# A change to a kernel

A Trainium2 kernel in raw Bass. Each change is traced through the code before it is run; then its result is given, and at the end why.

## The inputs

From the reference program:

~~~python
kernel_name = 'mk_adj_preln_d2_adj_r2_505a44'
~~~

The reference program's inputs, by name, type and shape:

~~~text
x: float32 [4096, 256]
adj: float32 [4096, 4096]
L0_gnn_weight: float32 [256, 256]
L0_gnn_bias: float32 [256]
L0_gnn_node_w: float32 [256, 1]
L0_gnn_edge_w: float32 [256, 256]
L1_gnn_W: float32 [256, 256]
~~~

## The kernel

This version passes the check below. Parts that the changes do not touch are left out, as marked.

~~~python
from contextlib import ExitStack
import concourse.bass as bass
from concourse import mybir
P = 128
ALU = mybir.AluOpType
# ... lines 6 to 11 stand in the diff
RADD = bass.bass_isa.ReduceOp.add
LN_EPS = 1e-5
EPS = 1e-10
# ... lines 15 to 20 stand in the diff
    NG = NB // GB
    KD = D // P
    DY = D + 1
# ... lines 24 to 29 stand in the diff
    rows = lambda t: t.rearrange("(b p) d -> p b d", p=P)
    x_r, out_r, th_r, ty_r = rows(x), rows(out), rows(table_h), rows(table_y)
    with ExitStack() as ctx:
        def sb(name, shape, dt=F32):
            return ctx.enter_context(nc.sbuf_tensor(name, shape, dt))
        def sem(name):
            return ctx.enter_context(nc.semaphore(name))
        bank = [ctx.enter_context(nc.psum_tensor(f"bank{i}", [P, CH], F32)) for i in range(8)]
        ident = sb("ident", [P, P])
        rhs_g = sb("rhs_g", [P, KD, DY])
        w0 = sb("w0", [P, KD, D])
        w1 = sb("w1", [P, KD, D])
        bias_bc = sb("bias_bc", [P, D])
        eps_t = sb("eps_t", [P, 1])
        GXW = 3 * D // 2
        gx = sb("gx", [P, NB, GXW])
        gx_b = gx[:, :, :].rearrange("p b c -> p (b c)").bitcast(BF16).rearrange("p (b c) -> p b c", b=NB)
        x1 = gx[:, :, 0:D]
        logit = sb("logit", [P, NB])
        natt = sb("natt", [P, NB])
# ... lines 50 to 64 stand in the diff
                n *= s
            words = n if dt == F32 else (n + 1) // 2
            v = work[:, off:off + words]
            if dt != F32:
                v = v.bitcast(dt)
            if len(shape) == 2:
                v = v.rearrange("p (a b) -> p a b", a=shape[0])
            if len(shape) == 3:
                v = v.rearrange("p (a b c) -> p a b c", a=shape[0], b=shape[1])
            return v, off + words
        bar = sem("bar")
        bars = {}
        def barrier(eng):
            n = bars.get(eng, 0) + 1
            bars[eng] = n
            eng.drain().then_inc(bar, 1)
            eng.wait_ge(bar, 5 * n)
        def skewed(eng, a, b, b_first=False):
# ... lines 83 to 99 left out
        grp = lambda g: bass.ds(g * GB, GB) if not isinstance(g, int) else slice(g * GB, g * GB + GB)
        at = lambda b, n=1: bass.ds(b, n) if not isinstance(b, int) else slice(b, b + n)
# ... lines 102 to 150 left out
        def front_product(t, f, rhs, n, g, k):
            t.wait_ge(f.hT, g + 2)
            t.wait_ge(f.prod_used, g + 1)
            for b in range(GB):
                for c in range(KD):
# ... lines 156 to 162 stand in the diff
        s_w = sem("s_w")
# ... lines 164 to 176 left out
        hn, o = arena(0, NB, D)
        hnT, o = arena(o, KD, N)
        em, o = arena(o, N)
        ad, o = arena(o, N)
        pt, o = arena(o, 2, CH)
        stg, o = arena(o, D)
        gf, o = arena(o, D)
        gT, o = arena(o, KD, P)
        xr, o = arena(o, D)
# ... lines 186 to 192 stand in the diff
        def ga_sp(e):
            e.dma_start(hn, th_r).then_inc(A["hn"], 16)
            with e.Fori(0, NB) as i:
                e.wait_ge(A["done"], i + 1)
                e.dma_start(ad, adj[bass.ds(i * P, P), :]).then_inc(A["adj"], 16)
                e.dma_start(xr, x[bass.ds(i * P, P), :]).then_inc(A["x"], 16)
            e.wait_ge(A["done"], NB + 1)
        def ga_dve(d):
            d.sem_inc(A["done"], 1)
            d.sem_inc(A["masked"], 2)
            d.wait_ge(A["hn"], 16)
            with d.Fori(0, NB) as t:
                d.wait_ge(A["stage_free"], t + 1)
                d.tensor_copy(stg, hn[:, bass.ds(t, 1), :])
                d.drain().then_inc(A["staged"], 1)
            with d.Fori(0, NB) as i:
                gb = gx_b[:, bass.ds(i, 1), :]
                d.tensor_tensor(gf, gb[:, :, 0:D], gb[:, :, D:2 * D], ALU.add)
                d.drain()
                d.tensor_tensor(gf, gf, gb[:, :, 2 * D:3 * D], ALU.add)
                d.drain().then_inc(A["g"], 1)
                d.wait_ge(A["adj"], 16 * (i + 1))
                d.tensor_scalar(em, ad, 0.0, NEG_BIG, ALU.is_le, ALU.mult)
                d.drain()
                for c in range(NCH):
                    d.wait_ge(A["scores"], NCH * i + c + 1)
                    d.tensor_tensor(em[:, c * CH:(c + 1) * CH], em[:, c * CH:(c + 1) * CH],
                                    bank[c % 2][:, :], ALU.add).then_inc(A["masked"], 1)
# ... lines 221 to 237 left out
        def ga_pe(t):
            t.sem_inc(A["stage_free"], 1)
            with t.Fori(0, NB) as i:
                t.wait_ge(A["staged"], i + 1)
                t.wait_ge(A["setTc"], i + 1)
                for c in range(KD):
                    last = t.transpose(bank[2][:, c * P:(c + 1) * P], stg[:, c * P:(c + 1) * P], ident[:, :])
                t.drain().then_inc(A["stage_free"], 1)
                t.sem_inc(A["setT"], 1)
            t.wait_ge(A["setTc"], NB + 1)
            with t.Fori(0, NB) as i:
                t.wait_ge(A["g"], i + 1)
                for c in range(KD):
                    last = t.transpose(bank[2][:, c * P:(c + 1) * P], gf[:, c * P:(c + 1) * P], ident[:, :])
                last.then_inc(A["gT"], 1)
                t.wait_ge(A["gTc"], i + 1)
                for c in range(NCH):
                    t.wait_ge(A["masked"], NCH * i + c + 1)
                    for k in range(KD):
                        last = t.matmul(bank[c % 2][:, :], gT[:, k, :], hnT[:, k, c * CH:(c + 1) * CH],
# ... lines 258 to 260 left out
                def add_chunk(c):
                    t.wait_ge(A["ptc"], NCH * i + c + 1)
                    for q in range(TPC):
                        n = c * TPC + q
                        last = t.matmul(bank[5][:, 0:D], pt[:, c % 2, q * P:(q + 1) * P], hn[:, n, :],
# ... lines 266 to 284 left out
        def ga_act(a):
            a.sem_inc(A["setTc"], 1)
            with a.Fori(0, NB) as t:
                a.wait_ge(A["setT"], t + 1)
                for c in range(KD):
                    a.activation(hnT[:, c, bass.ds(t * P, P)], bank[2][:, c * P:(c + 1) * P], ACT.Copy)
                a.drain().then_inc(A["setTc"], 1)
            with a.Fori(0, NB) as i:
                a.wait_ge(A["gT"], i + 1)
                a.activation(gT.rearrange("p a b -> p (a b)"), bank[2][:, 0:D], ACT.Copy).then_inc(A["gTc"], 1)
                a.wait_ge(A["max"], i + 1)
                a.activation(em, em, ACT.Exp, bias=sc[:, 1:2], accum_out=sc[:, 2:3]).then_inc(A["exp"], 1)
                for c in range(NCH):
                    a.wait_ge(A["pt"], NCH * i + c + 1)
                    a.activation(pt[:, c % 2, :], bank[3 + c % 2][:, :], ACT.Copy).then_inc(A["ptc"], 1)
                a.wait_ge(A["agg"], i + 1)
# ... lines 301 to 313 stand in the diff
        s_asked = sem("s_asked")
# ... lines 315 to 325 left out
        def then(d, ins):
            d.drain()
# ... lines 328 to 344 left out
        S1, S2, XN, MN, ATH, Z, TH, R, Q, GAM, GR, GM1, T1, T2, T3 = (cs(k) for k in range(15))
        def mobius_dve(d):
# ... lines 347 to 363 left out
            then(d, d.tensor_scalar(GM1, GAM, 1.0, None, ALU.subtract))
        def mobius_act(a):
            answer(a, XN, S1, ACT.Sqrt)
# ... lines 367 to 379 stand in the diff
                e.wait_ge(M["t"], NCH * (i + 1))
                e.wait_ge(M["alpha"], i + 1)
                e.dma_start(ad2, adj[bass.ds(i * P, P), :]).then_inc(M["adj"], 16)
        def gm_pe(t):
# ... lines 384 to 404 left out
        def gm_act(a):
            a.sem_inc(M["nomc"], 1)
            with a.Fori(0, NB) as i:
                for c in range(NCH):
                    a.wait_ge(M["t"], NCH * (i + 1) + c + 1)
                    a.activation(at2[:, c % 2, :], bank[3 + c % 2][:, :], ACT.Copy).then_inc(M["tc"], 1)
                a.wait_ge(M["nom"], i + 1)
                a.activation(nom[:, bass.ds(i, 1), :], bank[5][:, 0:DY], ACT.Copy)
                a.activation(fs[:, 0, :], bank[5][:, 0:D], ACT.Square, accum_out=S0[:, bass.ds(i, 1)])
                a.drain().then_inc(M["nomc"], 1)
        def gm_dve(d):
            d.sem_inc(M["alpha"], 1)
# ... lines 417 to 422 stand in the diff
            then(d, d.tensor_scalar(U1, den, 0.0, None, ALU.is_ge))
            then(d, d.tensor_scalar(U1, U1, 2.0, -1.0, ALU.mult, ALU.add))
            then(d, d.tensor_tensor(DN, den, U1, ALU.mult))
# ... lines 426 to 473 left out
        def _(e):
# ... lines 475 to 479 left out
            def load(g, k):
                e.wait_ge(f0.x_used, g + 1)
                e.dma_start(xs[:, k, :, :], x_r[:, grp(g), :]).then_inc(f0.x_in[k], 16)
            def store(g, k):
                e.wait_ge(f0.h, GB * (g + 1))
                e.dma_start(th_r[:, grp(g), :], hs[:, k, :, :]).then_inc(s_th, 16)
# ... lines 486 to 495 stand in the diff
                e.dma_start(ty_r[:, grp(g), :], ys[:, k, :, :]).then_inc(s_tyo[k], 16)
            for g in range(NG):
                store_y(g, g % 2)
# ... lines 499 to 505 stand in the diff
                e.dma_start(out_r[:, grp(g), :], x1[:, grp(g), :]).then_inc(s_out, 16)
            e.wait_ge(s_out, 16 * NG)
        @block.gpsimd
# ... lines 509 to 519 stand in the diff
                    p.wait_ge(s_rest, GB * g + b + 1)
                    p.tensor_copy(gx_b[:, blk, D:2 * D], res[:, k, b, :])
# ... lines 522 to 530 left out
            p.partition_all_reduce(cs(1)[:, 0:1], cs(0)[:, 0:1], P, RMAX)
            p.drain().then_inc(s_all, 1)
# ... lines 533 to 540 stand in the diff
            a.wait_ge(s_ident, 1)
            def norm(g, k):
# ... lines 543 to 548 left out
                for b in range(GB):
                    a.activation(hs[:, k, b, :], xs[:, k, b, :], ACT.Relu, bias=nmr[:, b:b + 1],
                                 scale=rstd[:, b:b + 1]).then_inc(f0.h, 1)
                a.drain().then_inc(f0.x_used, 1)
            def hi(g, k):
                for b in range(GB):
                    a.wait_ge(f0.prod, GB * (g + 2) + b + 1)
                    a.activation(gx_b[:, at(g * GB + b), 0:D], bank[2 + b][:, 0:D], ACT.Copy).then_inc(s_hi, 1)
            skewed(a, norm, hi)
            a.wait_ge(s_negmax, 1)
# ... lines 559 to 565 stand in the diff
                a.wait_ge(f1.h, GB * (g + 1))
                for b in range(GB):
                    a.activation(fs[:, 0, :], hs[:, k, b, :], ACT.Square, accum_out=S1[:, at(g * GB + b)])
                    a.drain()
            def mx_out(g, k):
# ... lines 571 to 575 left out
                a.sem_inc(f1.prod_used, 1)
            a.sem_inc(f1.prod_used, 1)
            skewed(a, norm1, mx_out)
# ... lines 579 to 584 stand in the diff
                for b in range(GB):
                    n = g * GB + b
                    a.activation(ys[:, g % 2, b, 0:D], mx[:, n, :], ACT.Copy, scale=GR[:, n:n + 1])
# ... lines 588 to 594 stand in the diff
            for n in range(NB):
                a.activation(nom[:, n, 0:D], nom[:, n, 0:D], ACT.Relu, scale=FF[:, n:n + 1])
# ... lines 597 to 601 left out
        def _(t):
# ... lines 603 to 607 left out
            for r in range(KD):
                for c in range(KD):
                    last = t.transpose(bank[6][:, (c * KD + r) * P:(c * KD + r + 1) * P],
# ... lines 611 to 613 left out
            for r in range(KD):
                for c in range(KD):
                    last = t.matmul(bank[7][:, r * D:(r + 1) * D], ewT[:, c, r * P:(r + 1) * P], ewT[:, c, :],
                                    start=(c == 0), stop=(c == KD - 1))
            last.then_inc(s_eet, 1)
            t.wait_ge(s_eet, 2)
# ... lines 620 to 631 stand in the diff
            d.wait_ge(s_ewT, 1)
            d.tensor_copy(ewT.rearrange("p a b -> p (a b)"), bank[6][:, :])
# ... lines 634 to 661 left out
            d.reciprocal(cs(1)[:, 3:4], cs(1)[:, 2:3])
# ... lines 663 to 669 stand in the diff
                front_hT(d, f1, g, k)
            with d.Fori(0, NG // 2) as j:
                first1(2 * j, 0)
                first1(2 * j + 1, 1)
            d.wait_ge(s_sq, 1)
# ... lines 675 to 681 stand in the diff
            d.wait_ge(s_us, 1)
# ... lines 683 to 701 left out
~~~

## The check

Each version is built for the chip and then run in the instruction-level simulator with its race detector on. The run must end, and the outputs must be finite and agree with the reference within bounds. A version can fail by a data race, a semaphore race, a deadlock, NaN or inf, wrong values, a read of memory that it has not written, or a refusal by the build. The simulator fills memory that was never written with NaN and refuses most reads of bytes that still belong to an earlier tile.

## Change 1, to the kernel above

~~~diff
--- before.py
+++ after.py
@@ -6,6 +6,7 @@
 ACT = mybir.ActivationFunctionType
 F32 = mybir.dt.float32
 BF16 = mybir.dt.bfloat16
+F16 = mybir.dt.float16
 I32 = mybir.dt.int32
 AX = mybir.AxisListType.X
 RMAX = bass.bass_isa.ReduceOp.max
@@ -15,6 +16,8 @@
 CLIP = 1.0 - 1e-7
 NEG_BIG = -9000000000000000.0
 GB = 4
+SLOTS = 16
+TILES = 5
 def gnn_program(nc, x, adj, weight, bias, node_w, edge_w, W1, out):
     N, D = x.shape
     NB = N // P
@@ -24,6 +27,14 @@
     DYP = DY + 3
     CH = 512
     NCH = N // CH
+    WORK = 29800
+    KEY = 256
+    BITS = N // KEY
+    UNITS = 2
+    UW = N // UNITS
+    GT = GB * TILES
+    EW = TILES * P
+    MASK = -(1 << 23)
     TPC = CH // P
     table_h = nc.dram_tensor("table_h", [N, D], F32, kind="Internal").ap()
     table_y = nc.dram_tensor("table_y", [N, DYP], F32, kind="Internal").ap()
@@ -50,15 +61,17 @@
         alpha = sb("alpha", [P, NB])
         col = sb("col", [P, 24, NB])
         cs = lambda k: col[:, k, :]
-        xs = sb("xs", [P, 2, GB, D])
-        hs = sb("hs", [P, 2, GB, D])
-        hT = sb("hT", [P, 2, GB, KD, P])
+        front = sb("front", [P, 3, 2 * GB * D])
+        xs = front[:, 0, :].rearrange("p (k b d) -> p k b d", k=2, b=GB)
+        hs = front[:, 1, :].rearrange("p (k b d) -> p k b d", k=2, b=GB)
+        hT = front[:, 2, :].rearrange("p (k b c n) -> p k b c n", k=2, b=GB, c=KD)
         stats = sb("stats", [P, GB, 6])
         mv = sb("mv", [P, GB, 2])
         std = sb("std", [P, GB])
         rstd = sb("rstd", [P, GB])
         nmr = sb("nmr", [P, GB])
-        work = sb("work", [P, 28000])
+        fs = sb("fs", [P, 2, D])
+        work = sb("work", [P, WORK])
         def arena(off, *shape, dt=F32):
             n = 1
             for s in shape:
@@ -156,7 +169,7 @@
                     last = t.matmul(bank[2 + b][:, 0:n], hT[:, k, b, c, :], rhs[:, c, 0:n],
                                     start=(c == 0), stop=(c == KD - 1))
                 last.then_inc(f.prod, 1)
-        ew, o = arena(0, KD, D)
+        ew, o = arena(2 * N, KD, D)
         ewT, o = arena(o, KD, D)
         res, o = arena(o, 2, GB, D)
         nw, o = arena(o, KD)
@@ -186,7 +199,7 @@
         ag, o = arena(o, D)
         agT, o = arena(o, KD, P)
         sc, o = arena(o, 8)
-        assert o <= 28000, o
+        assert o <= WORK, o
         A = {n: sem("ga_" + n) for n in (
             "hn", "staged", "stage_free", "setT", "setTc", "adj", "x", "done", "g", "gT", "gTc", "scores",
             "masked", "max", "exp", "weights", "pt", "ptc", "agg", "aggc", "aggT", "aggTc", "proj")}
@@ -301,13 +314,450 @@
                 a.activation(ag, bank[5][:, 0:D], ACT.Copy).then_inc(A["aggc"], 1)
                 a.wait_ge(A["aggT"], i + 1)
                 a.activation(agT.rearrange("p a b -> p (a b)"), bank[6][:, 0:D], ACT.Copy).then_inc(A["aggTc"], 1)
+        adu, o = arena(0, 2, UNITS, UW)
+        abf, o = arena(o, UNITS, UW, dt=BF16)
+        gat, o = arena(o, 2 * GT, D)
+        gat = gat.rearrange("p (k n) d -> p k n d", k=2)
+        key, o = arena(o, 2, KEY)
+        wid, o = arena(o, BITS, P, dt=BF16)
+        idb = wid[:, 0, :]
+        upper, o = arena(o, P, dt=BF16)
+        iow, o = arena(o, EW, dt=F16)
+        iok, o = arena(o, KEY)
+        posc, o = arena(o, TILES)
+        t16, o = arena(o, 2, GB, SLOTS)
+        ia, o = arena(o, GB, SLOTS)
+        ib, o = arena(o, GB, SLOTS)
+        wf, o = arena(o, GB, SLOTS)
+        cf, o = arena(o, GB, SLOTS)
+        tp, o = arena(o, GB, SLOTS)
+        r1, o = arena(o, GB, SLOTS)
+        e32, o = arena(o, GB, 2 * SLOTS)
+        s16, o = arena(o, GB, SLOTS)
+        nv, o = arena(o, 2, GB)
+        nvb, o = arena(o, GB, dt=BF16)
+        cnt, o = arena(o, 2, GB, UNITS)
+        ends, o = arena(o, 2, GB)
+        vt, o = arena(o, GB, 2 * SLOTS + 2, dt=F16)
+        oh, o = arena(o, 2 * GT, SLOTS)
+        oh = oh.rearrange("p (k n) s -> p k n s", k=2)
+        rr, o = arena(o, GT)
+        jt, o = arena(o, GT, SLOTS)
+        jj, o = arena(o, GT)
+        ixf, o = arena(o, 2, GT)
+        ee, o = arena(o, 2, GT)
+        e3, o = arena(o, GT, 4, dt=BF16)
+        ohe, o = arena(o, GT * 3, SLOTS, dt=BF16)
+        ohe = ohe.rearrange("p (n q) s -> p n q s", q=3)
+        es, o = arena(o, GB, SLOTS)
+        sm, o = arena(o, 6, GB)
+        pr, o = arena(o, 2, GB, SLOTS)
+        p3, o = arena(o, GB * 3, SLOTS, dt=BF16)
+        p3 = p3.rearrange("p (b q) s -> p b q s", q=3)
+        pe_, o = arena(o, GT)
+        aT, o = arena(o, 2, KD, P)
+        ot, o = arena(o, GT, P, dt=BF16)
+        am1, o = arena(o, EW, dt=BF16)
+        assert o <= WORK, o
+        xr2 = xs
+        flat = front[:, :, :].rearrange("p a n -> p (a n)")
+        am = flat[:, 2 * GB * D:2 * GB * D + GB * EW].bitcast(BF16).rearrange("p (k b e) -> p k b e", k=2, b=GB)
+        otp = flat[:, 2 * GB * D + GB * EW:2 * GB * D + GB * EW + 2 * EW].rearrange("p (k q n) -> p k q n", k=2, q=TILES)
+        junk = fs[:, :, :]
+        idx = sb("idx", [P, NB * TILES], I32)
+        first_e = sb("first_e", [P, NB])
+        last_e = sb("last_e", [P, NB])
+        bad = sb("bad", [P, NB])
+        badc = sb("badc", [P, 2])
+        pdum = sb("pdum", [P, 1])
+        flag = sb("flag", [P, 1], I32)
+        t6b = bank[6][:, :].bitcast(BF16)
+        L = {n: sem("fa_" + n) for n in (
+            "conv",
+            "pack",
+            "key",
+            "nv",
+            "start",
+            "m",
+            "v",
+            "idx",
+            "x",
+            "xb",
+            "ott",
+            "otc",
+            "exp_g",
+            "dot",
+            "ohe",
+            "es",
+            "smax",
+            "pexp",
+            "p3",
+            "pb",
+            "otp",
+            "agg",
+            "aggc",
+            "proj",
+            "x1",
+            "flag1")}
+        L["adj"] = [[sem(f"fa_adj{n}{h}") for h in range(UNITS)] for n in range(2)]
+        L["gat"] = [[sem(f"fa_gat{k}{b}") for b in range(GB)] for k in range(2)]
+        def fast_constants(p):
+            p.iota(iow, pattern=[[1, EW]], base=0, channel_multiplier=0, allow_small_or_imprecise_dtypes=True)
+            p.iota(iok, pattern=[[1, KEY]], base=0, channel_multiplier=0, allow_small_or_imprecise_dtypes=True)
+            p.iota(posc, pattern=[[P, TILES]], base=0, channel_multiplier=1, allow_small_or_imprecise_dtypes=True)
+            p.memset(wid, 0.0)
+            p.memset(upper, 1.0)
+            p.memset(bad[:, :], 0.0)
+            p.drain()
+            for m in range(BITS):
+                p.affine_select(out=wid[:, m, :], in_=wid[:, m, :], compare_op=ALU.not_equal, fill=float(1 << m),
+                                base=0, pattern=[[-1, P]], channel_multiplier=1)
+            p.affine_select(out=upper, in_=upper, compare_op=ALU.is_gt, fill=0.0, base=0, pattern=[[1, P]],
+                            channel_multiplier=-1)
+            p.drain()
+        def staged(eng, body):
+            body((0, 0), None, None)
+            body((1, 1), (0, 0), None)
+            with eng.Fori(0, (NG - 2) // 2) as j:
+                for k in (0, 1):
+                    g = 2 * j + k
+                    body((g + 2, k), (g + 1, 1 - k), (g, k))
+            body(None, (NG - 1, 1), (NG - 2, 0))
+            body(None, None, (NG - 1, 1))
+        def fast_load(e):
+            with e.Fori(0, (NB - 2) // 2) as j:
+                for n in range(2):
+                    for h in range(UNITS):
+                        e.wait_ge(L["conv"], 2 * UNITS * j + UNITS * n + h + 1)
+                        e.dma_start(adu[:, n, h, :], adj[bass.ds((2 * j + 2 + n) * P, P), h * UW:(h + 1) * UW]) \
+                            .then_inc(L["adj"][n][h], 16)
+        def fast_act(a):
+            a.sem_inc(L["otc"], 1)
+            a.sem_inc(L["aggc"], GB)
+            def body(wd, ls, at_):
+                for b in range(GB):
+                    if wd:
+                        g, k = wd
+                        for h in range(UNITS):
+                            a.wait_ge(L["adj"][b % 2][h], 16 * (2 * g + b // 2 + 1))
+                            a.wait_ge(L["pack"], UNITS * GB * g + UNITS * b + h + 1)
+                            a.activation(abf[:, h, :], adu[:, b % 2, h, :], ACT.Copy,
+                                         accum_out=cnt[:, k, b, h:h + 1]).then_inc(L["conv"], 1)
+                    if at_:
+                        g, k = at_
+                        if b == 0:
+                            a.wait_ge(L["otp"], GB * g + GB)
+                        a.wait_ge(L["ott"], GB * g + b + 1)
+                        a.activation(ot[:, b * TILES:(b + 1) * TILES, :],
+                                     t6b[:, 0:EW].rearrange("p (q n) -> p q n", q=TILES),
+                                     ACT.Copy).then_inc(L["otc"], 1)
+                if at_:
+                    g, k = at_
+                    a.wait_ge(L["smax"], g + 1)
+                    a.activation(pr[:, 0, :, :], es, ACT.Exp).then_inc(L["pexp"], 1)
+                    for b in range(GB):
+                        a.wait_ge(L["agg"], GB * g + b + 9)
+                        a.wait_ge(L["proj"], GB * g + b + 1)
+                        a.activation(aT[:, b % 2, :, :].rearrange("p c n -> p (c n)"), bank[4 + b % 2][:, 0:D],
+                                     ACT.Copy).then_inc(L["aggc"], 1)
+            staged(a, body)
+        def fast_pool(p):
+            def body(wd, ls, at_):
+                if ls:
+                    g, k = ls
+                    p.wait_ge(L["x1"], GB * g + GB)
+                    p.dma_start(xr2[:, k, :, :], x_r[:, grp(g), :]).then_inc(L["x"], 16)
+                    p.wait_ge(L["agg"], GB * g + GB)
+                    p.wait_ge(L["idx"], g + 1)
+                    p.tensor_copy(pdum[:, 0:1], eps_t[:, :])
+                    for n in range(GT):
+                        p.indirect_dma_start(gat[:, k, n, :], None, table_h,
+                                             bass.IndirectOffsetOnAxis(ix[:, k, n:n + 1], 0)) \
+                            .then_inc(L["gat"][k][n // TILES], 16)
+                    p.wait_ge(L["x"], 16 * (g + 1))
+                    for b in range(GB):
+                        p.tensor_tensor(xr2[:, k, b, :], xr2[:, k, b, :], bias_bc[:, :], ALU.add)
+                    p.drain().then_inc(L["xb"], 1)
+            staged(p, body)
+        ix = ixf.bitcast(I32)
+        def fast_flag(p):
+            p.wait_ge(L["flag1"], 1)
+            p.partition_all_reduce(badc[:, 1:2], badc[:, 0:1], P, RMAX)
+            p.drain()
+            p.tensor_copy(flag[:, :], badc[:, 1:2])
+            p.drain()
+        def general_if(eng, general=None, fast=None):
+            f = eng.value_load(flag[0:1, 0:1], min_val=0, max_val=1)
+            with eng.If(f > 0):
+                if general:
+                    general(eng)
+                eng.nop()
+            with eng.Else():
+                if fast:
+                    fast(eng)
+                eng.nop()
+        def fast_pe(t):
+            t.sem_inc(L["pack"], UNITS)
+            t.sem_inc(L["agg"], 2 * GB)
+            t.sem_inc(L["proj"], 2)
+            def body(wd, ls, at_):
+                for b in range(GB):
+                    if at_:
+                        g, k = at_
+                        t.wait_ge(L["otc"], GB * g + b + 1)
+                        for q in range(TILES):
+                            last = t.transpose(t6b[:, q * P:(q + 1) * P], am[:, k, b, q * P:(q + 1) * P], idb)
+                        last.then_inc(L["ott"], 1)
+                        if b == 0:
+                            t.wait_ge(L["aggc"], GB * g + GB)
+                        for q in range(TILES):
+                            n = b * TILES + q
+                            t.wait_ge(L["dot"], GT * g + n + 1)
+                            for c in range(3):
+                                last = t.matmul(bank[4 + n % 2][:, 0:D], am[:, k, b, q * P:(q + 1) * P],
+                                                gx_b[:, at(g * GB + b), c * D:(c + 1) * D],
+                                                start=(c == 0), stop=(c == 2))
+                            last.then_inc(L["exp_g"], 1)
+                    if wd:
+                        g, k = wd
+                        t.wait_ge(L["key"], GB * g + b + 1)
+                        for h in range(UNITS):
+                            t.wait_ge(L["conv"], UNITS * GB * g + UNITS * b + h + 1)
+                            for m in range(BITS // UNITS):
+                                mm = h * BITS // UNITS + m
+                                last = t.matmul(bank[b % 2][:, 0:KEY], wid[:, mm, :],
+                                                abf[:, h, m * KEY:(m + 1) * KEY],
+                                                start=(mm == 0), stop=(mm == BITS - 1))
+                            last.then_inc(L["pack"], 1)
+                if ls:
+                    g, k = ls
+                    t.wait_ge(L["nv"], g + 1)
+                    t.wait_ge(L["x1"], GB * g + GB)
+                    t.matmul(bank[7][:, 0:GB], upper, nvb, start=True, stop=True).then_inc(L["start"], 1)
+                    for b in range(GB):
+                        t.wait_ge(L["m"], GB * g + b + 1)
+                        for q in range(TILES):
+                            last = t.matmul(bank[2 + b // 2][:, ((b % 2) * TILES + q) * 33:
+                                                             ((b % 2) * TILES + q) * 33 + 33],
+                                            am[:, k, b, q * P:(q + 1) * P], vt[:, b, 0:33], start=True, stop=True)
+                        if b % 2:
+                            last.then_inc(L["v"], 1)
+                if at_:
+                    g, k = at_
+                    t.wait_ge(L["ohe"], g + 1)
+                    t.wait_ge(L["otc"], GB * g + GB + 1)
+                    t.wait_ge(L["x1"], GB * g + 2 * GB)
+                    for b in range(GB):
+                        for q in range(TILES):
+                            n = b * TILES + q
+                            last = t.matmul(bank[7][:, b * 48:b * 48 + 48], ot[:, n, :],
+                                            ohe[:, n, :, :].rearrange("p q s -> p (q s)"),
+                                            start=(q == 0), stop=(q == TILES - 1))
+                    last.then_inc(L["es"], 1)
+                    t.wait_ge(L["p3"], g + 1)
+                    if ls:
+                        t.wait_ge(L["idx"], g + 2)
+                    for b in range(GB):
+                        for q in range(TILES):
+                            n = (b % 2) * TILES + q
+                            last = t.matmul(bank[2 + b // 2][:, n * 48:n * 48 + 48], am[:, k, b, q * P:(q + 1) * P],
+                                            p3[:, b, :, :].rearrange("p q s -> p (q s)"), start=True, stop=True)
+                        if b % 2:
+                            last.then_inc(L["pb"], 1)
+                    def proj(b):
+                        t.wait_ge(L["aggc"], GB * g + GB + b + 1)
+                        t.wait_ge(L["x1"], GB * g + 2 * GB + b)
+                        for c in range(KD):
+                            last = t.matmul(bank[7][:, 0:D], aT[:, b % 2, c, :], w0[:, c, :],
+                                            start=(c == 0), stop=(c == KD - 1))
+                        last.then_inc(L["proj"], 1)
+                    for b in range(GB):
+                        t.wait_ge(L["gat"][k][b], 8 * TILES * (g - k) + 16 * TILES)
+                        t.wait_ge(L["otp"], GB * g + GB + b + 1)
+                        if b >= 2:
+                            t.wait_ge(L["aggc"], GB * g + b + 3)
+                        for c in range(KD):
+                            for q in range(TILES):
+                                last = t.matmul(bank[4 + b % 2][:, c * P:(c + 1) * P],
+                                                gat[:, k, b * TILES + q, c * P:(c + 1) * P], otp[:, b % 2, q, :],
+                                                start=(q == 0), stop=(q == TILES - 1))
+                        last.then_inc(L["agg"], 1)
+                        if b:
+                            proj(b - 1)
+                    proj(GB - 1)
+            staged(t, body)
+        def fast_dve(d):
+            d.sem_inc(L["key"], 2)
+            d.sem_inc(L["dot"], 2)
+            d.sem_inc(L["otp"], GB)
+            d.sem_inc(L["x1"], 2 * GB)
+            bc = lambda v, shape, axis: v.unsqueeze(axis).broadcast_to(shape)
+            def keys(g, k, pair):
+                bs = (2 * pair, 2 * pair + 1)
+                for b in bs:
+                    d.wait_ge(L["pack"], UNITS * GB * g + UNITS * (b + 1) + UNITS)
+                    d.scalar_tensor_tensor(key[:, b % 2, :], bank[b % 2][:, 0:KEY], float(KEY), iok, ALU.mult,
+                                           ALU.add).then_inc(L["key"], 1)
+                d.drain()
+                for b in bs:
+                    d.max(t16[:, k, b, 0:8], key[:, b % 2, :])
+                d.drain()
+                for b in bs:
+                    d.match_replace(key[:, b % 2, :], t16[:, k, b, 0:8], key[:, b % 2, :], -1.0)
+                d.drain()
+                for b in bs:
+                    d.max(t16[:, k, b, 8:16], key[:, b % 2, :])
+                d.drain()
+            def edge_list(g, k):
+                ti, tw = ia.bitcast(I32), ib.bitcast(I32)
+                then(d, d.tensor_copy(ti, t16[:, k, :, :]))
+                then(d, d.tensor_scalar(tw, ti, 8, None, ALU.logical_shift_right))
+                then(d, d.tensor_scalar(ti, ti, KEY - 1, None, ALU.bitwise_and))
+                d.tensor_copy(wf, tw)
+                then(d, d.tensor_copy(cf, ti))
+                then(d, d.tensor_scalar(tp.bitcast(I32), wf.bitcast(I32), MASK, None, ALU.bitwise_and))
+                d.tensor_tensor(r1, wf, tp, ALU.subtract)
+                then(d, d.scalar_tensor_tensor(e32[:, :, 0:SLOTS], tp, float(KEY), cf, ALU.mult, ALU.add))
+                then(d, d.tensor_scalar(tp.bitcast(I32), r1.bitcast(I32), MASK, None, ALU.bitwise_and))
+                then(d, d.scalar_tensor_tensor(e32[:, :, SLOTS:], tp, float(KEY), cf, ALU.mult, ALU.add))
+                for b in range(GB):
+                    d.max(s16[:, b, 0:8], e32[:, b, :])
+                d.drain()
+                for b in range(GB):
+                    d.match_replace(e32[:, b, :], s16[:, b, 0:8], e32[:, b, :], -1.0)
+                d.drain()
+                for b in range(GB):
+                    d.max(s16[:, b, 8:16], e32[:, b, :])
+                d.drain()
+                d.tensor_scalar(wf, s16, float(KEY), None, ALU.is_ge)
+                then(d, d.tensor_copy(ti, s16))
+                d.tensor_reduce(nv[:, k, :], wf, AX, ALU.add)
+                then(d, d.tensor_scalar(tw, ti, 8, None, ALU.logical_shift_right))
+                d.tensor_copy(nvb, nv[:, k, :])
+                d.drain().then_inc(L["nv"], 1)
+                then(d, d.tensor_scalar(ti, ti, KEY - 1, None, ALU.bitwise_and))
+                then(d, d.tensor_copy(tp, tw))
+                d.tensor_copy(vt[:, :, SLOTS:2 * SLOTS], ti)
+                then(d, d.tensor_scalar(tw, tp.bitcast(I32), 23, None, ALU.logical_shift_right))
+                d.tensor_copy(vt[:, :, 0:SLOTS], tw)
+                then(d, d.tensor_reduce(alpha[:, grp(g)], cnt[:, k, :, :], AX, ALU.add))
+                d.tensor_tensor(sm[:, 5, :], alpha[:, grp(g)], nv[:, k, :], ALU.not_equal)
+                d.wait_ge(L["start"], g + 1)
+                then(d, d.tensor_copy(ends[:, 0, :], bank[7][:, 0:GB]))
+                d.tensor_copy(vt[:, :, 2 * SLOTS:2 * SLOTS + 1].rearrange("p b o -> p (b o)"), ends[:, 0, :])
+                then(d, d.tensor_tensor(ends[:, 1, :], ends[:, 0, :], nv[:, k, :], ALU.add))
+                d.tensor_copy(first_e[:, grp(g)], ends[:, 0, :])
+                d.tensor_copy(last_e[:, grp(g)], ends[:, 1, :])
+                d.scalar_tensor_tensor(bad[:, grp(g)], ends[:, 1, :], float(EW), sm[:, 5, :], ALU.is_gt, ALU.max)
+                for b in range(GB):
+                    then(d, d.tensor_scalar(am1, iow, ends[:, 1, b:b + 1], None, ALU.is_lt))
+                    d.scalar_tensor_tensor(am[:, k, b, :], iow, ends[:, 0, b:b + 1], am1, ALU.is_ge, ALU.mult)
+                    d.drain().then_inc(L["m"], 1)
+                for v in range(2):
+                    half = slice(v * GT // 2, (v + 1) * GT // 2)
+                    sel = bank[2 + v][:, 0:33 * GT // 2].rearrange("p (n s) -> p n s", s=33)
+                    d.wait_ge(L["v"], 2 * g + v + 1)
+                    d.tensor_tensor(rr[:, half].rearrange("p (b q) -> p b q", q=TILES), bc(posc, [P, 2, TILES], 1),
+                                    sel[:, :, 32].rearrange("p (b q) -> p b q", q=TILES), ALU.subtract)
+                    d.tensor_copy(jt[:, half, :], sel[:, :, SLOTS:2 * SLOTS])
+                    d.drain()
+                    d.scalar_tensor_tensor(jt[:, half, :], sel[:, :, 0:SLOTS], float(KEY), jt[:, half, :], ALU.mult,
+                                           ALU.add)
+                then(d, d.tensor_tensor(oh[:, k, :, :], bc(iok[:, 0:SLOTS], [P, GT, SLOTS], 1),
+                                        bc(rr, [P, GT, SLOTS], 2), ALU.is_equal))
+                then(d, d.tensor_tensor(jt, jt, oh[:, k, :, :], ALU.mult))
+                then(d, d.tensor_reduce(jj, jt, AX, ALU.add))
+                then(d, d.tensor_scalar(jj, jj, float(127 * KEY + N - 1), float(127 * KEY), ALU.min, ALU.subtract))
+                then(d, d.tensor_scalar(ix[:, k, :], jj, 0.0, None, ALU.max))
+                d.tensor_copy(idx[:, bass.ds(g * GT, GT) if not isinstance(g, int) else slice(g * GT, g * GT + GT)],
+                              ix[:, k, :])
+                d.drain().then_inc(L["idx"], 1)
+            def dots(g, k, b):
+                d.wait_ge(L["gat"][k][b], 8 * TILES * (g - k) + 16 * TILES)
+                for q in range(TILES):
+                    n = b * TILES + q
+                    d.wait_ge(L["exp_g"], GT * g + n + 1)
+                    d.tensor_tensor_reduce(out=junk[:, n % 2, :], in0=gat[:, k, n, :], in1=bank[4 + n % 2][:, 0:D],
+                                           scale=1.0, scalar=0.0, op0=ALU.mult, op1=ALU.add,
+                                           accum_out=ee[:, 0, n:n + 1]).then_inc(L["dot"], 1)
+            def scores(g, k):
+                d.drain()
+                e = ee[:, 0, :]
+                r = ee[:, 1, :]
+                then(d, d.tensor_copy(e3[:, :, 0], e))
+                then(d, d.tensor_tensor(r, e, e3[:, :, 0], ALU.subtract))
+                then(d, d.tensor_copy(e3[:, :, 1], r))
+                then(d, d.tensor_tensor(e3[:, :, 2], r, e3[:, :, 1], ALU.subtract))
+                d.tensor_tensor(ohe, bc(oh[:, k, :, :], [P, GT, 3, SLOTS], 2),
+                                bc(e3[:, :, 0:3], [P, GT, 3, SLOTS], 3), ALU.mult)
+                d.drain().then_inc(L["ohe"], 1)
+                sp = bank[7][:, 0:GB * 48].rearrange("p (b q s) -> p b q s", b=GB, q=3)
+                then(d, d.tensor_tensor(pr[:, 1, :, :], bc(iok[:, 0:SLOTS], [P, GB, SLOTS], 1),
+                                        bc(nv[:, k, :], [P, GB, SLOTS], 2), ALU.is_ge))
+                d.wait_ge(L["es"], g + 1)
+                then(d, d.scalar_tensor_tensor(es, pr[:, 1, :, :], -1e30, sp[:, :, 2, :], ALU.mult, ALU.add))
+                then(d, d.tensor_tensor(es, es, sp[:, :, 1, :], ALU.add))
+                then(d, d.tensor_tensor(es, es, sp[:, :, 0, :], ALU.add))
+                then(d, d.tensor_reduce(sm[:, 0, :], es, AX, ALU.max))
+                d.tensor_tensor(es, es, bc(sm[:, 0, :], [P, GB, SLOTS], 2), ALU.subtract)
+                d.drain().then_inc(L["smax"], 1)
+                d.wait_ge(L["pexp"], g + 1)
+                pf, pq = pr[:, 0, :, :], pr[:, 1, :, :]
+                d.tensor_reduce(sm[:, 1, :], pf, AX, ALU.add)
+                then(d, d.tensor_copy(p3[:, :, 0, :], pf))
+                then(d, d.tensor_tensor(pq, pf, p3[:, :, 0, :], ALU.subtract))
+                then(d, d.tensor_copy(p3[:, :, 1, :], pq))
+                d.tensor_tensor(p3[:, :, 2, :], pq, p3[:, :, 1, :], ALU.subtract)
+                d.drain().then_inc(L["p3"], 1)
+                then(d, d.reciprocal(sm[:, 2, :], sm[:, 1, :]))
+                d.tensor_tensor(sm[:, 3, :], sm[:, 2, :], natt[:, grp(g)], ALU.mult)
+                for v in range(2):
+                    half = slice(v * GT // 2, (v + 1) * GT // 2)
+                    sel = bank[2 + v][:, 0:48 * GT // 2].rearrange("p (n q s) -> p n q s", q=3, s=SLOTS)
+                    d.wait_ge(L["pb"], 2 * g + v + 1)
+                    then(d, d.tensor_tensor(jt[:, half, :], sel[:, :, 2, :], oh[:, k, half, :], ALU.mult))
+                    for q in (1, 0):
+                        then(d, d.tensor_tensor(pbt, sel[:, :, q, :], oh[:, k, half, :], ALU.mult))
+                        then(d, d.tensor_tensor(jt[:, half, :], jt[:, half, :], pbt, ALU.add))
+                then(d, d.tensor_reduce(pe_, jt, AX, ALU.add))
+                for b in range(GB):
+                    d.wait_ge(L["agg"], GB * g + b + 7)
+                    for q in range(TILES):
+                        n = b * TILES + q
+                        d.tensor_scalar(otp[:, b % 2, q, :], ot[:, n, :], pe_[:, n:n + 1], None, ALU.mult)
+                    d.drain().then_inc(L["otp"], 1)
+                    if b:
+                        new_x(g, k, b - 1)
+                new_x(g, k, GB - 1)
+            def new_x(g, k, b):
+                d.wait_ge(L["xb"], g + 1)
+                d.wait_ge(L["proj"], GB * g + b + 3)
+                d.scalar_tensor_tensor(x1[:, at(g * GB + b), :], bank[7][:, 0:D], sm[:, 3, b:b + 1],
+                                       xr2[:, k, b, :], ALU.mult, ALU.add).then_inc(L["x1"], 1)
+            def body(wd, ls, at_):
+                for pair in range(2):
+                    if at_:
+                        dots(*at_, 2 * pair)
+                        dots(*at_, 2 * pair + 1)
+                    if wd:
+                        keys(*wd, pair)
+                if ls:
+                    edge_list(*ls)
+                if at_:
+                    scores(*at_)
+            staged(d, body)
+            d.drain()
+            then(d, d.tensor_reduce(badc[:, 0:1], bad[:, :], AX, ALU.max))
+            d.drain().then_inc(L["flag1"], 1)
+        pbt = junk[:, :, :].rearrange("p a b -> p (a b)")[:, 0:GT // 2 * SLOTS].rearrange("p (n s) -> p n s", s=SLOTS)
         mx, o = arena(0, NB, D)
         ys, o = arena(o, 2, GB, DYP)
-        assert o <= 28000
+        assert o <= WORK, o
         s_mx = sem("s_mx")
         s_sq = sem("s_sq")
         s_ys = sem("s_ys")
         s_gm = sem("s_gm")
+        s_ysz = sem("s_ysz")
         s_tyo = [sem("s_tyo0"), sem("s_tyo1")]
         s_cc = sem("s_cc")
         s_cd = sem("s_cd")
@@ -367,13 +817,12 @@
             answer(a, MN, S2, ACT.Sqrt)
             answer(a, ATH, T2, ACT.Ln)
             answer(a, TH, Z, ACT.Tanh)
-        yr, o = arena(0, NB, DYP)
-        nom, o = arena(o, NB, DY)
+        nom, nom_end = arena(0, NB, DY)
+        yr, o = arena(nom_end, NB, DYP)
         ad2, o = arena(o, N)
         at2, o = arena(o, 2, CH)
-        assert o <= 28000, o
+        assert o <= WORK, o
         M = {n: sem("gm_" + n) for n in ("y", "adj", "adj_used", "t", "tc", "nom", "nomc", "alpha")}
-        fs = sb("fs", [P, 2, D])
         def gm_sp(e):
             e.dma_start(yr, ty_r).then_inc(M["y"], 16)
             with e.Fori(0, NB) as i:
@@ -417,6 +866,96 @@
             with d.Fori(0, NB) as i:
                 d.wait_ge(M["adj"], 16 * (i + 1))
                 d.tensor_reduce(alpha[:, bass.ds(i, 1)], ad2, AX, ALU.add).then_inc(M["alpha"], 1)
+        assert nom_end <= WORK
+        gt2, o = arena(nom_end, 2 * GT, DYP)
+        gt2 = gt2.rearrange("p (k n) d -> p k n d", k=2)
+        otf, o = arena(o, 2 * TILES, P)
+        otf = otf.rearrange("p (k q) n -> p k q n", k=2)
+        iow2, o = arena(o, EW, dt=F16)
+        idb2, o = arena(o, P, dt=BF16)
+        mm2, o = arena(o, 2, EW, dt=BF16)
+        mm1, o = arena(o, EW, dt=BF16)
+        ix2f, o = arena(o, 2, GT)
+        se2, o = arena(o, 2, 2 * GB)
+        assert o <= WORK, o
+        ix2 = ix2f.bitcast(I32)
+        F = {n: sem("fm_" + n) for n in (
+            "const",
+            "idx",
+            "m",
+            "t",
+            "tc",
+            "nom",
+            "nomc")}
+        F["gat"] = [[sem(f"fm_gat{k}{b}") for b in range(GB)] for k in range(2)]
+        def fm_pool(p):
+            p.iota(iow2, pattern=[[1, EW]], base=0, channel_multiplier=0, allow_small_or_imprecise_dtypes=True)
+            p.tensor_copy(idb2, ident[:, :])
+            p.drain().then_inc(F["const"], 1)
+            with p.Fori(0, NG // 2) as j:
+                for k in (0, 1):
+                    g = 2 * j + k
+                    p.wait_ge(F["idx"], g + 1)
+                    p.wait_ge(F["nom"], GB * g + GB)
+                    p.tensor_copy(pdum[:, 0:1], eps_t[:, :])
+                    for n in range(GT):
+                        p.indirect_dma_start(gt2[:, k, n, :], None, table_y,
+                                             bass.IndirectOffsetOnAxis(ix2[:, k, n:n + 1], 0)) \
+                            .then_inc(F["gat"][k][n // TILES], 16)
+        def fm_dve(d):
+            d.sem_inc(F["m"], 2)
+            d.wait_ge(F["const"], 1)
+            with d.Fori(0, NG // 2) as j:
+                for k in (0, 1):
+                    g = 2 * j + k
+                    d.wait_ge(F["nom"], GB * g + GB)
+                    d.tensor_copy(ix2[:, k, :], idx[:, bass.ds(g * GT, GT)])
+                    d.tensor_copy(se2[:, k, 0:GB], first_e[:, grp(g)])
+                    d.tensor_copy(se2[:, k, GB:2 * GB], last_e[:, grp(g)])
+                    d.drain().then_inc(F["idx"], 1)
+                    for b in range(GB):
+                        d.wait_ge(F["t"], GB * g + b + 1)
+                        then(d, d.tensor_scalar(mm1, iow2, se2[:, k, GB + b:GB + b + 1], None, ALU.is_lt))
+                        d.scalar_tensor_tensor(mm2[:, b % 2, :], iow2, se2[:, k, b:b + 1], mm1, ALU.is_ge, ALU.mult)
+                        d.drain().then_inc(F["m"], 1)
+        def fm_pe(t):
+            t.sem_inc(F["t"], 2)
+            t.sem_inc(F["nom"], 2 * GB)
+            t.wait_ge(F["const"], 1)
+            with t.Fori(0, NG // 2) as j:
+                for k in (0, 1):
+                    g = 2 * j + k
+                    for b in range(GB):
+                        t.wait_ge(F["m"], GB * g + b + 3)
+                        t.wait_ge(F["tc"], GB * g + b + 1)
+                        tb = bank[6 + b % 2][:, :].bitcast(BF16)
+                        for q in range(TILES):
+                            last = t.transpose(tb[:, q * P:(q + 1) * P], mm2[:, b % 2, q * P:(q + 1) * P], idb2)
+                        last.then_inc(F["t"], 1)
+                        t.wait_ge(F["tc"], GB * g + b + 3)
+                        t.wait_ge(F["gat"][k][b], 8 * TILES * (g - k) + 16 * TILES)
+                        t.wait_ge(F["nomc"], GB * g + b + 1)
+                        for q in range(TILES):
+                            last = t.matmul(bank[4 + b % 2][:, 0:DY], otf[:, b % 2, q, :],
+                                            gt2[:, k, b * TILES + q, 0:DY], start=(q == 0), stop=(q == TILES - 1))
+                        last.then_inc(F["nom"], 1)
+        def fm_act(a):
+            a.sem_inc(F["tc"], 2)
+            a.sem_inc(F["nomc"], 2)
+            with a.Fori(0, NG // 2) as j:
+                for k in (0, 1):
+                    g = 2 * j + k
+                    for b in range(GB):
+                        a.wait_ge(F["t"], GB * g + b + 3)
+                        a.wait_ge(F["nom"], GB * g + 2 * GB + b - 1)
+                        a.activation(otf[:, b % 2, :, :],
+                                     bank[6 + b % 2][:, :].bitcast(BF16)[:, 0:EW].rearrange("p (q n) -> p q n", q=TILES),
+                                     ACT.Copy).then_inc(F["tc"], 1)
+                        a.wait_ge(F["nom"], GB * g + 2 * GB + b + 1)
+                        a.activation(nom[:, at(g * GB + b), :], bank[4 + b % 2][:, 0:DY], ACT.Copy)
+                        a.activation(fs[:, b % 2, :], bank[4 + b % 2][:, 0:D], ACT.Square,
+                                     accum_out=S0[:, at(g * GB + b)])
+                        a.drain().then_inc(F["nomc"], 1)
         S0, DN, RD, S4, WW, NN, TA, SS1, FF, S5, F3, U1, U2, U3, U4 = (cs(k) for k in range(15))
         den = nom[:, :, D]
         def midpoint_dve(d):
@@ -486,10 +1025,15 @@
                 e.wait_ge(s_th, 16 * (g + 1))
                 e.sem_inc(s_stored, 1)
             e.sem_inc(s_stored, 2)
+            for n in range(2):
+                for h in range(UNITS):
+                    e.dma_start(adu[:, n, h, :], adj[n * P:(n + 1) * P, h * UW:(h + 1) * UW]).then_inc(L["adj"][n][h], 16)
             load(0, 0)
             skewed(e, lambda g, k: load(g + 1, 1 - k) if not isinstance(g, int) or g + 1 < NG else None, store)
             barrier(e)
-            ga_sp(e)
+            fast_load(e)
+            barrier(e)
+            general_if(e, ga_sp)
             barrier(e)
             def store_y(g, k):
                 e.wait_ge(s_ys, g + 1)
@@ -499,7 +1043,7 @@
             for k in (0, 1):
                 e.wait_ge(s_tyo[k], 16 * NG // 2)
             barrier(e)
-            gm_sp(e)
+            general_if(e, gm_sp)
             barrier(e)
             for g in range(NG):
                 e.wait_ge(s_o, GB * (g + 1))
@@ -509,11 +1053,11 @@
         def _(p):
             p.memset(ident[:, :], 0.0)
             p.memset(eps_t[:, :], LN_EPS)
-            p.memset(ys[:, :, :, :], 0.0)
             p.drain()
             p.affine_select(out=ident[:, :], in_=ident[:, :], compare_op=ALU.not_equal, fill=1.0, base=0,
                             pattern=[[-1, P]], channel_multiplier=1)
             p.drain().then_inc(s_ident, 1)
+            fast_constants(p)
             def split(g, k):
                 for b in range(GB):
                     blk = at(g * GB + b)
@@ -533,8 +1077,17 @@
             p.wait_ge(s_exp, 1)
             p.partition_all_reduce(cs(1)[:, 2:3], cs(0)[:, 2:3], P, RADD)
             p.drain().then_inc(s_all, 1)
-            for _ in range(4):
-                barrier(p)
+            barrier(p)
+            fast_pool(p)
+            fast_flag(p)
+            barrier(p)
+            general_if(p)
+            barrier(p)
+            p.memset(ys, 0.0)
+            p.drain().then_inc(s_ysz, 1)
+            barrier(p)
+            general_if(p, None, fm_pool)
+            barrier(p)
         @block.scalar
         def _(a):
             a.sem_inc(f0.x_used, 2)
@@ -559,7 +1112,9 @@
             a.activation(natt[:, :], logit[:, :], ACT.Exp, bias=cs(1)[:, 1:2], accum_out=cs(0)[:, 2:3])
             a.drain().then_inc(s_exp, 1)
             barrier(a)
-            ga_act(a)
+            fast_act(a)
+            barrier(a)
+            general_if(a, ga_act)
             barrier(a)
             def norm1(g, k):
                 front_norm(a, f1, x1[:, grp(g), :], g, k)
@@ -579,6 +1134,7 @@
             a.drain().then_inc(s_sq, 1)
             mobius_act(a)
             a.wait_ge(s_gm, 1)
+            a.wait_ge(s_ysz, 1)
             for g in range(NG):
                 if g >= 2:
                     a.wait_ge(s_tyo[g % 2], 16 * (g // 2))
@@ -588,7 +1144,7 @@
                     a.activation(ys[:, g % 2, b, D:DY], GM1[:, n:n + 1], ACT.Copy)
                 a.drain().then_inc(s_ys, 1)
             barrier(a)
-            gm_act(a)
+            general_if(a, gm_act, fm_act)
             barrier(a)
             midpoint_act(a)
             a.wait_ge(s_u, 1)
@@ -620,12 +1176,14 @@
             skewed(t, lambda g, k: front_transpose(t, f0, g, k),
                    lambda g, k: front_product(t, f0, rhs_g, DY, g, k), b_first=True)
             barrier(t)
-            ga_pe(t)
+            fast_pe(t)
+            barrier(t)
+            general_if(t, ga_pe)
             barrier(t)
             skewed(t, lambda g, k: front_transpose(t, f1, g, k),
                    lambda g, k: front_product(t, f1, w1, D, g, k), b_first=True)
             barrier(t)
-            gm_pe(t)
+            general_if(t, gm_pe, fm_pe)
             barrier(t)
         @block.vector
         def _(d):
@@ -663,7 +1221,9 @@
             d.drain()
             d.tensor_scalar(natt[:, :], natt[:, :], cs(1)[:, 3:4], None, ALU.mult)
             barrier(d)
-            ga_dve(d)
+            fast_dve(d)
+            barrier(d)
+            general_if(d, ga_dve)
             barrier(d)
             def first1(g, k):
                 front_stats(d, f1, x1[:, grp(g), :], g)
@@ -675,7 +1235,7 @@
             mobius_dve(d)
             d.drain().then_inc(s_gm, 1)
             barrier(d)
-            gm_dve(d)
+            general_if(d, gm_dve, fm_dve)
             barrier(d)
             midpoint_dve(d)
             d.drain().then_inc(s_u, 1)
~~~

### Trace

1. The diff in order.
 - Constants: F16, SLOTS=16, TILES=5, WORK=29800, KEY=256, BITS=N/256, UNITS=2, UW=N/2, GT=20, EW=640.
 - `xs`, `hs`, `hT` become views of one `front` buffer; `fs` moves up; `work` grows. `ew` starts at 2*N instead of 0.
 - A fast attention stage is added: `adu`, `abf`, `gat`, `key`, `cnt`, `oh`, `ot` and others in the arena, `am` and `otp` over `hs`/`hT`, semaphores `L`, banks 0 to 7.
 - `nom` moves before `yr`; a fast midpoint stage is added with `F` semaphores, `gt2`, `otf`, `mm2` and banks 4 to 7.
 - Engine programs: sync preloads `adu`; pool runs `fast_constants`, and its `ys` memset moves later and is signalled by `s_ysz`; each engine gets the fast stage, an extra barrier and `general_if`.

2. Shapes. Bank 6 is evacuated whole for KD*KD*P columns, so KD=2, D=256, DY=257, DYP=260. The arena of `ga` holds about 6N plus 2568 words under 28000, which fits N=4096. Then NB=32, NG=8, BITS=16, UW=2048.

3. Space. In words: `adu` 8192, `abf` to 10240, `gat` to 20480, `key` to 20992, `wid` to 22016, `iok` to 22656, `oh` to 24107, `ohe` to 25067, `aT` to 25911, `ot` to 27191, `am1` to 27511, below 29800. `am` takes 2560 words from 2048 of `flat` and `otp` 1280 more, ending at 5888 of 6144. For the whole SBUF: `work` 119200, `gx` 49152, `front` 24576, `col` 3072, weights and `rhs_g` 6152, the rest near 5.2 KB: about 207400 bytes. The Trainium skill's SBUF page gives about 208 KiB usable, 212992 bytes. The printed allocations fit.

4. Could the early `adu` load hit live front data? `adu` covers words 0 to 8191 and `ew` now begins at 2*N=8192. No overlap. `fast_constants` writes from 20992 on; the printed front buffers end far lower, and the few unprinted ones are not visible. Closed as far as shown.

5. `adu` reuse. `fast_load` at j, n, h waits `conv >= 4j+2n+h+1`, which is the conversion of tile 2j+n, half h, the old content of that slot. Act waits `adj[b%2][h] >= 16*(2g+b//2+1)`. For tile 8 (g=2, b=0) that is 80, the fifth load into slot 0. One DMA is in flight per semaphore, as the Trainium skill's DMA page requires for a safe count of 16. Closed.

6. `abf` reuse. Act unit u=8g+2b+h waits `pack >= u+1`, and PE starts pack at 2. So unit u needs matmul units 0 to u-2 done, which freed `abf[:, h]`. Right for `abf`.

7. The same Act instruction writes `accum_out=cnt[:, k, b, h:h+1]`. `cnt` has two slots in k. DVE reads it in `edge_list(g, k)`: `d.tensor_reduce(alpha[:, grp(g)], cnt[:, k, :, :], AX, ALU.add)`. Question: what keeps Act from writing group g+2 into slot k before DVE has read group g?

8. Middle trip, (wd g+2, ls g+1, at g). Act's preceding body (wd g+1, ls g, at g-1) ended by waiting `L["smax"] >= g`. DVE runs `edge_list(g)` before `scores(g-1)` in that trip, so smax g comes after the read. The reuse is ordered there.

9. First trips. `staged` calls body((0,0), None, None), then body((1,1), (0,0), None), then the loop with g=0: body((2,0), (1,1), (0,0)). In the second body `at_` is None, so Act has only the wd lines and no smax wait. It enters the third body at b=0, wd=(2,0), h=0: `adj[0][0] >= 80` and `pack >= 17`. It then writes `cnt[:, 0, 0, 0:1]`. Its `ott` wait comes only after both halves of b=0.

10. What do those waits imply about DVE? Pack 17 is 2 initial plus 15 matmul units, the last being tile 7, h=0. PE's unit for tile 7 waits `key >= 4+3+1 = 8`, that is 2 initial plus six DVE key writes, tiles 0 to 5. On DVE, tile 5 belongs to `keys(1, 1, 0)`. After it come `keys(1, 1, 1)`, which waits `pack >= 16` and `pack >= 18`, and only then `edge_list(0, 0)` with the read of `cnt[:, 0]`. The read lies after the last DVE event that Act has seen.

11. Can the load supply the missing edge? Tile 8 half 0 waits `conv >= 13`, an Act event of tile 6. That gives nothing from DVE beyond step 10. The second half, u=17, needs pack 18, unit 15 done, still no later DVE event. `L["start"]`, `L["m"]` and `L["nv"]` are signalled around the read but only PE waits for nv and m, in `if ls`, after all its wd units of that trip. Act waits on none of them before these writes.

12. Hence the Act writes of `cnt[:, 0, 0, 0]` and `cnt[:, 0, 0, 1]` for group 2 and the DVE read of all of `cnt[:, 0]` for group 0 are unordered. DVE has two key extractions and about twenty drained small operations before the read, so the write may well come first. The result would be a wrong alpha in group 0 and a raised `bad`, which sends the kernel to the general stage; the access is a race.

13. Other slots. `gat` for group g waits `agg >= 4g+4` with 8 initial, so group g-2 is done; counts 80 and 160 match 40*(g-k)+80. `xr2` waits `x1 >= 4g+4`, likewise. `otp` waits `agg >= 4g+b+7`, which frees slot b%2. Closed.

14. Banks. Bank 4 or 5 for `agg` waits aggc for b>=2, and the next group's product waits `aggc >= 4g+4`. Banks 2 and 3 for pb wait `idx >= g+2`, after DVE used the v results. Bank 7 is held by `x1` and by `es`/`p3`. The bf16 transposes fill 1280 bytes of bank 6 in even unit-step runs, which the Trainium skill's PSUM page allows.

15. Midpoint. `fm_act` waits `nom >= 4g+b+7` with 8 initial, so `otf[b%2]` is free; `mm2` waits `F["t"] >= 4g+b+1` with 2 initial. `ys` is zeroed after a barrier and Act waits `s_ysz`. Closed for `otf`, `mm2` and `ys`.

16. Weighing. The unordered `cnt` reuse of steps 9 to 12 is present on every schedule, early in the fast stage, and nothing printed orders it. No certain build refusal or deadlock was found. The forecast is that the race detector stops on `cnt`, an SBUF write against a read.

Verdict before the run: it fails with a data race (chance of passing: 12 in 100).

### Result

The version failed with a data race.

~~~text
RaceCondition: Single-core race (core 0)
READ(work) without proper synchronization with prior op WRITE(work) which is Activation instruction #90, but this READ is only synchronized with Activation instructions through #89.
Prior Instruction I-1323 : ACT Activation wait:S[fa_pack]>=R[Activation_tmp_1320] out=[dt.bfloat16@work_set+16384:[[59600, 128], [1, 2048]], dt.float32@work_set+23375:[[29800, 128], [1, 1]]] in=[dt.float32@work_set:[[29800, 128], [1, 2048]], 0, 1, 0] func=ActivationFunctionType.Copy  update:S[fa_conv]++1
Current Instruction I-5287 : DVE TensorReduce out=[dt.float32@alpha_set:[[32, 128], [1, 4]]] in=[dt.float32@work_set+23375:[[29800, 128], [2, 4], [1, 2]]] op=AluOpType.add axis=AxisListType.X 
~~~

## Why change 1 failed

Another version passed the same check. Against the failing version (the hunks that bear on the fault; 8 others are left out):

~~~diff
--- before.py
+++ after.py
@@ -438,6 +434,8 @@
                 for b in range(GB):
                     if wd:
                         g, k = wd
+                        if b == 0 and not isinstance(g, int):
+                            a.wait_ge(L["nv"], g - 1)
                         for h in range(UNITS):
                             a.wait_ge(L["adj"][b % 2][h], 16 * (2 * g + b // 2 + 1))
                             a.wait_ge(L["pack"], UNITS * GB * g + UNITS * b + h + 1)
@@ -616,31 +615,34 @@
                 d.tensor_copy(wf, tw)
                 then(d, d.tensor_copy(cf, ti))
                 then(d, d.tensor_scalar(tp.bitcast(I32), wf.bitcast(I32), MASK, None, ALU.bitwise_and))
-                d.tensor_tensor(r1, wf, tp, ALU.subtract)
-                then(d, d.scalar_tensor_tensor(e32[:, :, 0:SLOTS], tp, float(KEY), cf, ALU.mult, ALU.add))
-                then(d, d.tensor_scalar(tp.bitcast(I32), r1.bitcast(I32), MASK, None, ALU.bitwise_and))
-                then(d, d.scalar_tensor_tensor(e32[:, :, SLOTS:], tp, float(KEY), cf, ALU.mult, ALU.add))
-                for b in range(GB):
-                    d.max(s16[:, b, 0:8], e32[:, b, :])
+                for v in range(BPW):
+                    if v + 1 < BPW:
+                        d.tensor_tensor(r1, (wf, r1)[v > 0], tp, ALU.subtract)
+                    then(d, d.scalar_tensor_tensor(e48[:, :, v * SLOTS:(v + 1) * SLOTS], tp, float(KEY), cf,
+                                                   ALU.mult, ALU.add))
+                    if v + 1 < BPW:
+                        then(d, d.tensor_scalar(tp.bitcast(I32), r1.bitcast(I32), MASK, None, ALU.bitwise_and))
+                for b in range(GB):
+                    d.max(s16[:, b, 0:8], e48[:, b, :])
                 d.drain()
                 for b in range(GB):
-                    d.match_replace(e32[:, b, :], s16[:, b, 0:8], e32[:, b, :], -1.0)
+                    d.match_replace(e48[:, b, :], s16[:, b, 0:8], e48[:, b, :], -1.0)
                 d.drain()
                 for b in range(GB):
-                    d.max(s16[:, b, 8:16], e32[:, b, :])
+                    d.max(s16[:, b, 8:16], e48[:, b, :])
                 d.drain()
                 d.tensor_scalar(wf, s16, float(KEY), None, ALU.is_ge)
                 then(d, d.tensor_copy(ti, s16))
                 d.tensor_reduce(nv[:, k, :], wf, AX, ALU.add)
                 then(d, d.tensor_scalar(tw, ti, 8, None, ALU.logical_shift_right))
                 d.tensor_copy(nvb, nv[:, k, :])
+                d.tensor_reduce(alpha[:, grp(g)], cnt[:, k, :, :], AX, ALU.add)
                 d.drain().then_inc(L["nv"], 1)
                 then(d, d.tensor_scalar(ti, ti, KEY - 1, None, ALU.bitwise_and))
                 then(d, d.tensor_copy(tp, tw))
                 d.tensor_copy(vt[:, :, SLOTS:2 * SLOTS], ti)
                 then(d, d.tensor_scalar(tw, tp.bitcast(I32), 23, None, ALU.logical_shift_right))
                 d.tensor_copy(vt[:, :, 0:SLOTS], tw)
-                then(d, d.tensor_reduce(alpha[:, grp(g)], cnt[:, k, :, :], AX, ALU.add))
                 d.tensor_tensor(sm[:, 5, :], alpha[:, grp(g)], nv[:, k, :], ALU.not_equal)
                 d.wait_ge(L["start"], g + 1)
                 then(d, d.tensor_copy(ends[:, 0, :], bank[7][:, 0:GB]))
~~~

The repeated unit is `a.activation(abf[:, h, :], ..., accum_out=cnt[:, k, b, h:h+1])`. Both accesses start at `work_set+23375`: the arena sums to 23375 at `cnt`, so this is slot k=0, b=0, h=0. I-5287 writes `alpha_set` offset 0 and reads all of `cnt[:, 0]`, so it is group 0; the write is group 2's.

Act unit 16 waits `adj[0][0] >= 80` and `pack >= 17`. With pack starting at 2, that proves PE units 0 to 14. Unit 14 needed `key >= 8`, six DVE key writes, the last in `keys(1, 1, 0)`. DVE's `edge_list(0, 0)` comes later, and the second `staged` body gives Act no `smax` wait. Later bodies have one, so only this first reuse is open.

The first hunk shown makes Act wait `L["nv"] >= g - 1`, which is 1 for group 2. The second moves the `alpha` reduction before the drain that increments `nv`. Both are needed, and together they cure the race.

The rule, from the code and message: a slot that another engine reads may be rewritten only after a wait that covers that read. The Trainium skill's overview page says engines synchronise only through semaphores, so a chip can also lose group 0's count (not run): `bad` may rise needlessly, or a missed edge pass unseen. `cnt` is new, so the passing kernel had no such access.

The trace in hindsight. Steps 9 to 12 decided it: `pack >= 17`, six key writes and the missing `smax` wait in the second body. The message confirms the pair, the address and N=4096 (rows of 2048, `alpha` row of 32). Step 4 rested on left-out front lines. The message does not settle steps 13 to 15; the passing version ran in the simulator, but with 8 of its hunks left out the print does not show that it keeps those waits. Step 12's prediction that `bad` rises was not run.

To carry over. When one instruction writes two double-buffered outputs, check each output's reader against its waits, and check the pipeline's first trips, where a guarding wait in a later stage is absent.
